# A change to a kernel

A Trainium2 kernel in Tile for eight cores. Each change is traced through the code before it is run; then its result is given, and at the end why.

## The inputs

From the reference program:

~~~python
kernel_name = 'mk_seq_postln_d1_jaxref_r4_d4c86f'
_drawn_inputs = setup_float32
def setup_float32(seed: int=0):
    np.random.seed(seed)
    _w = jnp.asarray
    def _L0_attn_setup():
        import jax, jax.numpy as jnp
        import numpy as np
        B, T, D = (2, 512, 1024)
        H = 32
        HKV = 1
        HD = D // H
        key = jax.random.key(0)
        ks = jax.random.split(key, 9)
        s = lambda fan_in: 1.0 / np.sqrt(fan_in)
        return {'x': jax.random.normal(ks[0], (B, T, D), dtype=jnp.float32), 'wq_w': jax.random.normal(ks[1], (H * HD, D), dtype=jnp.float32) * s(D), 'wq_b': jax.random.normal(ks[2], (H * HD,), dtype=jnp.float32) * 0.02, 'wk_w': jax.random.normal(ks[3], (HKV * HD, D), dtype=jnp.float32) * s(D), 'wk_b': jax.random.normal(ks[4], (HKV * HD,), dtype=jnp.float32) * 0.02, 'wv_w': jax.random.normal(ks[5], (HKV * HD, D), dtype=jnp.float32) * s(D), 'wv_b': jax.random.normal(ks[6], (HKV * HD,), dtype=jnp.float32) * 0.02, 'wo_w': jax.random.normal(ks[7], (D, H * HD), dtype=jnp.float32) * s(H * HD), 'wo_b': jax.random.normal(ks[8], (D,), dtype=jnp.float32) * 0.02}
    _L0_attn_in = _L0_attn_setup()
    def _L0_ffn_setup():
        import jax, jax.numpy as jnp
        import numpy as np
        FP8_MAX = 448.0
        EPS = 1e-12
        key = jax.random.key(0)
        kx, kw = jax.random.split(key)
        x = jax.random.normal(kx, (8, 512, 1024), dtype=jnp.float32)
        weight = jax.random.normal(kw, (1024, 1024), dtype=jnp.float32) * 0.02
        return {'x': x, 'weight': weight}
    _L0_ffn_in = _L0_ffn_setup()
    _d = {'L0_attn_x': _L0_attn_in['x'], 'L0_attn_wq_w': _L0_attn_in['wq_w'], 'L0_attn_wq_b': _L0_attn_in['wq_b'], 'L0_attn_wk_w': _L0_attn_in['wk_w'], 'L0_attn_wk_b': _L0_attn_in['wk_b'], 'L0_attn_wv_w': _L0_attn_in['wv_w'], 'L0_attn_wv_b': _L0_attn_in['wv_b'], 'L0_attn_wo_w': _L0_attn_in['wo_w'], 'L0_attn_wo_b': _L0_attn_in['wo_b'], 'L0_ffn_weight': _L0_ffn_in['weight']}
    _x0 = _d['L0_attn_x']
    _d['L0_attn_x'] = jax.random.normal(jax.random.fold_in(jax.random.key(0), 1), (2, 2048, 1024), dtype=_x0.dtype)
    del _x0
    return _d
def setup_float32(seed=0):
    import zlib
    import numpy as np
    out = dict(_drawn_inputs(seed))
    spreads = {}
    factors = {'L0_attn_wq_b': 31.818, 'L0_attn_wk_b': 64.0, 'L0_attn_wo_b': 3.015}
    for name, (base, spread) in spreads.items():
        noise = np.random.default_rng([zlib.crc32(name.encode()), seed]).standard_normal(out[name].shape)
        drawn = base * np.exp(spread * noise) if base else spread * noise
        out[name] = jnp.asarray(drawn.astype(out[name].dtype))
    for name, factor in factors.items():
        out[name] = (out[name] * factor).astype(out[name].dtype)
    return out
def setup_inputs():
    return {k: jnp.asarray(v).astype(jnp.bfloat16) for k, v in setup_float32(0).items()}
~~~

## The kernel

This version passes the check below. Parts that the changes do not touch are left out, as marked.

~~~python
from concourse import bass, mybir
from concourse.libnrt import PhysicalAddress, get_dma_mask_from_physical
from concourse.replica_groups import logical_to_physical_core_id
BF = mybir.dt.bfloat16
F32 = mybir.dt.float32
ACTF = mybir.ActivationFunctionType
ALU = mybir.AluOpType
ENG = mybir.EngineType
AX = mybir.AxisListType
D, H, HD, NT = 1024, 32, 32, 512
EPS = 1e-5
PE_NS = 1 / 1.95
TILES = [3, 1, 0, 2]
ALL8 = [list(range(8))]
NEG = -1e30
SAFE_SCORE = 76.0
def input_shard_spec():
    eight = ("core_a", "core_b", "hbm")
    return {"L0_attn_x": ("core_a", None, None),
            "L0_attn_wo_w": (None, eight)}
def kernel(tc, ins, outs):
    nc = tc.nc
    PSUM = bass.MemoryType.PSUM
    with tc.tile_pool(name="const", bufs=1) as cp, \
         tc.tile_pool(name="pt", bufs=5) as ptp, \
         tc.tile_pool(name="work", bufs=2) as wp, \
         tc.tile_pool(name="ps_s", bufs=2, space=PSUM) as ps_s, \
         tc.tile_pool(name="ps_a", bufs=1, space=PSUM) as ps_a, \
         tc.tile_pool(name="ps_m", bufs=1, space=PSUM) as ps_m, \
         tc.manual_schedule(engines={ENG.PE, ENG.Activation, ENG.DVE, ENG.Pool, ENG.SP}):
        body(tc, nc, ins, outs[0], cp, ptp, wp, ps_s, ps_a, ps_m)
def body(tc, nc, ins, out, cp, ptp, wp, ps_s, ps_a, ps_m):
    startup = tc.tile_pool(name="startup", bufs=1)
# ... lines 34 to 40 left out
    def after(dma, dep, why):
        tc.add_manual_dep(dma.ins, dep.ins.name,
                          mybir.DependencyInfo(mybir.DependencyClass.Sync, mybir.DependencyReason.DATA), reason=why)
    pid_s = nc.sync.partition_id()
    c_s = nc.sync.snap(pid_s % 4)
    wkvn = sp.tile([64, D], BF, name="wkvn")
# ... lines 47 to 49 left out
    xnat = sp.tile([128, 4, D], BF, name="xnat")
# ... lines 51 to 53 left out
    wqn = sp.tile([128, 3, D], BF, name="wqn")
    nc.sync.dma_start(out=wqn[:, 0:2, :], in_=wq[0:256, :].rearrange("(h p) d -> p h d", p=128))
    nc.sync.dma_start(out=wqn[:, 2, :], in_=wq[bass.ds(pid_s * 128, 128), :])
    bnat = sp.tile([32, 128], BF, name="bnat")
    ident = cp.tile([128, 128], BF, name="ident")
    hsel = cp.tile([128, 4], BF, name="hsel")
    nrm = cp.tile([128, 16], F32, name="nrm")
    nc.vector.memset(hsel[:], 0.0)
    for g in range(4):
        nc.vector.memset(hsel[32 * g:32 * g + 32, g:g + 1], 1.0)
    ones = cp.tile([128, 128], BF, name="ones")
    nc.vector.memset(ones[:], 1.0)
    nc.vector.memset(ident[:], 1.0)
    nc.vector.memset(bnat[:], 0.0)
    row = lambda b: b[:].rearrange("(o p) -> o p", o=1)
    nc.scalar.dma_start(out=bnat[16:17, 32:64], in_=row(bv))
    nc.scalar.dma_start(out=bnat[0:8, :], in_=bq[:].rearrange("(h p) -> h p", p=128))
    nc.scalar.dma_start(out=bnat[8:16, :], in_=bo[:].rearrange("(h p) -> h p", p=128))
    nc.scalar.preload_act_table_set("natural_log_exp_and_others")
    nc.gpsimd.affine_select(out=ident[:], in_=ident[:], pattern=[[-1, 128]], compare_op=ALU.is_equal,
                            fill=0.0, base=0, channel_multiplier=1)
    m4 = sp.tile([32, 4, 128], BF, name="m4")
    nc.vector.memset(m4[:], 1.0)
    nc.gpsimd.affine_select(out=m4[:].rearrange("j c (e i) -> j c e i", e=4),
                            in_=m4[:].rearrange("j c (e i) -> j c e i", e=4),
                            pattern=[[1, 4], [-1, 4], [-4, 32]], compare_op=ALU.is_ge,
                            fill=0.0, base=0, channel_multiplier=4)
    pd = [cp.tile([128, 4, 4, 4, 128], BF, name=f"pd{i}") for i in range(2)]
    def zero_pd(eng, i):
        for e in range(1, 4):
            eng.memset(pd[i][:, e, :, :, 0:32 * e], 0.0)
# ... lines 85 to 88 left out
    msel = sp.tile([32, 128], BF, name="msel")
    nc.vector.tensor_copy(msel[:], m4[:, bass.ds(c_v, 1), :].rearrange("j o p -> j (o p)"))
    warm = ps_s.tile([128, 512], F32, name="warm", tag="s")
    def warmup(n):
        for i in range(n):
            for k in range(4):
                nc.tensor.matmul(warm[:, k * 128:(k + 1) * 128], ones[:], ones[:], start=True, stop=True)
    warmup(8)
    wkvT = sp.tile([128, 8, 64], BF, name="wkvT")
    biasT = cp.tile([128, 32], F32, name="biasT")
    mask = cp.tile([128, 32], BF, name="mask")
    pt = ps_a.tile([128, 8, 64], BF, name="tpa", tag="a")
# ... lines 101 to 104 left out
    xT = sp.tile([128, 8, NT], BF, name="xT")
    kvl = sp.tile([64, NT], BF, name="kvl")
    pkv = ps_m.tile([64, 512], F32, name="pkv", tag="m")
    tps = []
    def kv_mm(a):
        cs = slice(a * 128, (a + 1) * 128)
        for d in range(8):
            nc.tensor.matmul(pkv[:, cs], wkvT[:, d, :], xT[:, d, cs], start=(d == 0), stop=(d == 7))
    tp1 = ps_s.tile([128, 3, 8, 128], BF, name="tp", tag="s")
    tp2 = None
    for a in range(4):
        if a == 3:
            tp2 = ps_s.tile([128, 3, 8, 128], BF, name="tp2", tag="s")
# ... lines 118 to 127 left out
        if a == 3:
            pt = ps_a.tile([128, 64], BF, name="tpb", tag="a")
# ... lines 130 to 135 left out
    wqTl = sp.tile([128, 3, 8, 128], BF, name="wqTl")
    tq = [ps_a.tile([128, 8, 128], BF, name="tpq", tag="a")[:], tp2[:, 1, :, :], tp2[:, 2, :, :]]
# ... lines 138 to 141 left out
    wqT = sp.tile([128, 8, 8, 128], BF, name="wqT")
    kva = sp.tile([64, 8, NT], BF, name="kva")
    with tc.collective(replica_groups=ALL8, shared_outs=[wqT[:], kva[:]], sems=2) as cc:
        s0, s1 = cc.sems
        i0 = cc.remote_dma_broadcast_einops(kva[:], kvl[:], remote_sem=s0, repeat="R p f -> S p R f")
        i1 = cc.remote_dma_broadcast_einops(wqT[:].rearrange("p r d h -> p r (d h)"),
                                            wqTl[:, 2, :, :].rearrange("p d h -> p (d h)"),
                                            remote_sem=s1, repeat="R p f -> S p R f")
        cc.wait_inc(s0, i0, acquire=[kva[:]])
        cc.wait_inc(s1, i1, acquire=[wqT[:]])
    qT = cp.tile([128, 8, NT], BF, name="qT")
    xbT = cp.tile([128, 8, NT], BF, name="xbT")
    kT = cp.tile([128, 16, 4, 32], BF, name="kT")
    vT = sp.tile([32, 16, 4, 32], BF, name="vT")
    vv = cp.tile([128, 16, 33], BF, name="vv")
    nc.vector.memset(vv[:, :, 32:33], 1.0)
    def pieces(mms, per, hold):
        out_, cur, cols, first = [], [], 0, True
        for i, (c, f) in enumerate(mms):
            cur.append(f)
            cols += c
            if cols >= per or i == len(mms) - 1:
                lastp = i == len(mms) - 1
                out_.append((cols * PE_NS, first, hold if lastp else 0, (lambda fs=cur: [f() for f in fs])))
                cur, cols, first = [], 0, False
        return out_
    def run(items):
        for it in items:
            it[3]()
    tail = [None]
    def mtile(shape, dtype, name):
        if tail[0] is None:
            return ps_m.tile(shape, dtype, name=name, tag="m")
        tail[0] += 1
        return (ps_m, ps_s, ps_s)[tail[0] % 3].tile(shape, dtype, name=name, tag="mss"[tail[0] % 3])
    def wq_l(h, d):
        return wqTl[:, h, d, :] if h < 2 else wqT[:, h, d, :]
    def qa_items(h0, nh, alt=False):
        st = {}
        cs = slice(TILES[0] * 128, TILES[0] * 128 + 128)
        def mm(k, d):
            if k == 0 and d == 0:
                st["pq"] = ps_a.tile([128, nh, 128], F32, name="pq", tag="a") if alt else mtile([128, nh, 128], F32, "pq")
            nc.tensor.matmul(st["pq"][:, k, :], wq_l(h0 + k, d), xT[:, d, cs], start=(d == 0), stop=(d == 7))
            if k == nh - 1 and d == 7:
                nc.vector.tensor_tensor(qT[:, h0:h0 + nh, cs], st["pq"][:],
                                        biasT[:, h0:h0 + nh].unsqueeze(2).to_broadcast([128, nh, 128]), op=ALU.add)
        return pieces([(128, lambda k=k, d=d: mm(k, d)) for k in range(nh) for d in range(8)], 512, 600)
    def qb_items(h):
        st = {}
        lo, hi = (0, 384) if TILES[0] == 3 else (128, 512)
        def mm(d):
            if d == 0:
                st["pq"] = mtile([128, 384], F32, "pq")
            nc.tensor.matmul(st["pq"][:], wq_l(h, d), xT[:, d, lo:hi], start=(d == 0), stop=(d == 7))
            if d == 7:
                nc.vector.tensor_scalar(qT[:, h, lo:hi], st["pq"][:], biasT[:, h:h + 1], None, op0=ALU.add)
        return pieces([(384, lambda d=d: mm(d)) for d in range(8)], 384, 600)
    woT = cp.tile([128, 8, D], BF, name="woT")
    def wo_items():
        st = {}
        def tr(d):
            if d == 0:
                st["p"] = mtile([128, 8, 128], BF, "tpo")
            nc.tensor.transpose(st["p"][:, d, :], won[:, d, :], ident[:])
            if d == 7:
                woS = sp.tile([128, D], BF, name="woS")
                woC = sp.tile([128, D], BF, name="woC")
                sm = sp.tile([128, 2], F32, name="wsum")
                nc.vector.tensor_copy(woS[:], st["p"][:].rearrange("p d h -> p (d h)"))
                nc.vector.reduce_sum(sm[:, 0:1], woS[:], axis=AX.X)
                nc.vector.tensor_scalar(sm[:, 1:2], sm[:, 0:1], 1.0 / D, None, op0=ALU.mult)
                nc.vector.tensor_scalar(woC[:], woS[:], sm[:, 1:2], None, op0=ALU.subtract)
                with tc.collective(replica_groups=ALL8, shared_outs=[woT[:]], sems=1) as cc:
                    (recv,) = cc.sems
                    inc = cc.remote_dma_broadcast_einops(woT[:], woC[:], remote_sem=recv, repeat="R p f -> S p R f")
                    cc.wait_inc(recv, inc, acquire=[woT[:]])
        return pieces([(128, lambda d=d: tr(d)) for d in range(8)], 512, 900)
    def xmean_pre(eng=None):
        for o in range(8):
            nc.gpsimd.tensor_scalar(xbT[:, o, :], xT[:, o, :], biasT[:, 8 + o:9 + o], None, op0=ALU.add)
        xs = sp.tile([128, NT], F32, name="xs")
        nc.gpsimd.tensor_tensor(xs[:], xbT[:, 0, :], xbT[:, 1, :], op=ALU.add)
        for o in range(2, 8):
            nc.gpsimd.tensor_tensor(xs[:], xs[:], xbT[:, o, :], op=ALU.add)
        xs16 = sp.tile([128, 2, NT], BF, name="xs16")
        nc.gpsimd.tensor_copy(xs16[:, 0, :], xs[:])
        nc.gpsimd.tensor_tensor(xs16[:, 1, :], xs[:], xs16[:, 0, :], op=ALU.subtract)
        return xs16
    def xmean_items():
        def f():
            p = mtile([128, 512], F32, "pk")
            for k in range(2):
                nc.tensor.matmul(p[:], ones[:, 0:128], xs16[:, k, :], start=(k == 0), stop=(k == 1))
            xm = sp.tile([128, NT], BF, name="xm")
            nc.vector.tensor_scalar(xm[:], p[:], 1.0 / D, None, op0=ALU.mult)
            for o in range(8):
                nc.gpsimd.tensor_tensor(xbT[:, o, :], xbT[:, o, :], xm[:], op=ALU.subtract)
        return [(525.0, True, 900, f)]
    delayed = []
    now = [0]
    def delay(n, f):
        delayed.append((now[0] + n, f))
    def post_items(t, A, again=False):
        last = t == TILES[-1] and not again
        qs = slice(t * 128, (t + 1) * 128)
        st = {}
        hsplit = 6 if last else 8
        def tr(h):
            if h == 0:
                st["AT"] = wp.tile([128, 8, 128], BF, name="AT", tag="AT")
            if h in (0, hsplit):
                st["h0"] = h
                st["p"] = mtile([128, 8, 128], BF, "tpt")
            nc.tensor.transpose(st["p"][:, h - st["h0"], :], A[:, h * 128:(h + 1) * 128], ident[:])
            if h == 7:
                trdone.add(t)
            if h in (hsplit - 1, 7):
                nc.vector.tensor_copy(st["AT"][:, st["h0"]:h + 1, :], st["p"][:, 0:h + 1 - st["h0"], :])
        def wom(ob, k, h, h0, h1):
            o = ob * 4 + k
            if k == 0 and h == h0:
                st["p"] = mtile([128, 4, 128], F32, "pk")
                if ob == 0 and h1 == 8:
                    st["hT"] = wp.tile([128, 8, 128], BF, name="hT", tag="hT")
                    st["hs"] = wp.tile([128, 8, 128], BF, name="hs", tag="hs")
            nc.tensor.matmul(st["p"][:, k, :], woT[:, h, o * 128:(o + 1) * 128], st["AT"][:, h, :],
                             start=(h == h0), stop=(h == h1 - 1))
            if k == 3 and h == h1 - 1:
                os = slice(ob * 4, ob * 4 + 4)
                if h1 < 8:
                    if ob == 0:
                        st["hP"] = sender["lp"].tile([128, 8, 128], F32, name="hP")
                    nc.vector.tensor_tensor(st["hP"][:, os, :], st["p"][:], xbT[:, os, qs], op=ALU.add)
                    return
                hT, hs = st["hT"], st["hs"]
                nc.vector.tensor_tensor(hT[:, os, :], st["p"][:], st["hP"][:, os, :] if last else xbT[:, os, qs],
                                        op=ALU.add)
                if last:
                    nc.scalar.activation(hs[:, os, :], hT[:, os, :], ACTF.Square)
                else:
                    nc.gpsimd.tensor_tensor(hs[:, os, :], hT[:, os, :], hT[:, os, :], op=ALU.mult)
        def half(n, i):
            hT = st["hT"]
            if i == 0:
                st["p%d" % n] = mtile([128, 512], F32, "pk")
                if n == 0:
                    if not last:
                        st["u"] = wp.tile([128, D], F32, name="u", tag="u")
                    st["bs"] = wp.tile([128, 2, 6], F32, name="bs", tag="bs")
                    st["s"] = wp.tile([128, 8], F32, name="sm", tag="sm")
# ... lines 293 to 307 left out
        def stats():
            ps = mtile([128, 1], F32, "pst")
            for d in range(8):
                nc.tensor.matmul(ps[:], st["hs"][:, d, :], ones[:, 0:1], start=(d == 0), stop=(d == 7))
            nc.vector.tensor_scalar(st["s"][:, 0:1], ps[:], 1.0 / D, EPS, op0=ALU.mult, op1=ALU.add)
        def fin():
            s = st["s"]
            mv = wp.tile([128, 2], F32, name="mv", tag="mv")
            nc.vector.bn_aggr(mv[:], st["bs"][:])
            nc.vector.scalar_tensor_tensor(s[:, 1:2], s[:, 0:1], EPS, mv[:, 1:2], op0=ALU.mult, op1=ALU.add)
            def act():
                nc.scalar.activation(s[:, 2:3], s[:, 1:2], ACTF.Ln)
                nc.scalar.activation(s[:, 3:4], s[:, 2:3], ACTF.Exp, scale=-0.5)
                y = wp.tile([128, D], BF, name="y", tag="y")
                if last:
                    nc.vector.scalar_tensor_tensor(s[:, 4:5], mv[:, 0:1], -1.0, s[:, 3:4], op0=ALU.mult, op1=ALU.mult)
                    nc.vector.tensor_scalar(y[:, 0:512], st["p0"][:], mv[:, 0:1], s[:, 3:4],
                                            op0=ALU.subtract, op1=ALU.mult)
                    nc.scalar.activation(y[:, 512:1024], st["p1"][:], ACTF.Identity, bias=s[:, 4:5], scale=s[:, 3:4])
                    send(y, t * 128, 2)
                else:
                    nc.vector.tensor_scalar(y[:], st["u"][:], mv[:, 0:1], s[:, 3:4], op0=ALU.subtract, op1=ALU.mult)
                    resend(y, t * 128) if again else send(y, t * 128, 1)
            delay(0 if last else 2, act)
        trs = lambda h0, h1: pieces([(128, lambda h=h: tr(h)) for h in range(h0, h1)], 512, 600)
        wos = lambda ob, h0, h1: pieces([(128, lambda k=k, h=h: wom(ob, k, h, h0, h1)) for k in range(4)
                                         for h in range(h0, h1)], 512, 700)
        ffn = lambda n: pieces([(512 if i < 8 else 128, lambda i=i: half(n, i)) for i in range(12)], 512, 1300)
        if last:
            early = trs(0, 6) + wos(0, 0, 6) + wos(1, 0, 6)
            order = [(0, 0, 4), (1, 0, 4), (0, 4, 12), (1, 4, 12)]
            ff = [(0.0, False, 0, lambda n=n, a=a, b=b: [half(n, i) for i in range(a, b)]) for n, a, b in order]
            return early, trs(6, 8) + wos(0, 6, 8) + wos(1, 6, 8) + ff + [(0.0, False, 0, stats), (0.0, False, 0, fin)]
        return [], (trs(0, 8) + wos(0, 0, 8) + wos(1, 0, 8) + ffn(0) + [(8 * 25.0, True, 400, stats)] + ffn(1)
                    + [(0.0, False, 0, fin)])
    sender = {}
    def open_sends():
        late = sender["pool"] = tc.tile_pool(name="late", bufs=1)
        lp = sender["lp"] = late.__enter__()
        land = []
        for i, t in enumerate(TILES):
            if i < 2:
                land.append(nc.dram_tensor(f"land{i}", [8, 128, D], BF)[:].rearrange("r p d -> p r d"))
            else:
                land.append(lp.tile([128, 8, D], BF, name=f"ya{i}")[:])
        sender["land"] = land
        nall = sender["nall"] = lp.tile([128, 8, 2], F32, name="nall")
        sender["cm"] = tc.collective(replica_groups=ALL8, shared_outs=land + [nall[:]], sems=len(TILES) + 2)
        cc = sender["cc"] = sender["cm"].__enter__()
        sender["n"] = 0
        sender["sem"] = 1
        inc = cc.remote_dma_broadcast_einops(nall[:], sender["r"][:], remote_sem=cc.sems[0], repeat="R p f -> S p R f")
        cc.wait_inc(cc.sems[0], inc, acquire=[nall[:]])
    def close_sends():
        sender["cm"].__exit__(None, None, None)
        redo()
        sender["pool"].__exit__(None, None, None)
    def send(y, j0, parts):
        if "cc" not in sender:
            while "r" not in sender:
                do_fill(fill.pop(0))
            startup.__exit__(None, None, None)
            open_sends()
        cc, i = sender["cc"], sender["n"]
        sender["n"] += 1
        w = D // parts
        land = [(sender["land"][i][:, :, k * w:(k + 1) * w], y[:, k * w:(k + 1) * w]) for k in range(parts)]
        sems = [cc.sems[sender["sem"] + k] for k in range(parts)]
        sender["sem"] += parts
        for arm in tc.SwitchCoreId([ENG.Pool]):
            rank = arm.logical % 8
            phys = [logical_to_physical_core_id(arm.logical - rank + r, arm.node_id_4, trn_type="TRN2")
                    for r in range(8)]
            masks = [get_dma_mask_from_physical(phys[r], phys[0]) for r in range(8)]
            if rank:
                to = PhysicalAddress.from_phys(phys[0], node_id=arm.node_id_4)
                for (ya, yy), recv in zip(land, sems):
                    cc.remote_dma(ya[:, rank, :], yy, remote_sem=recv, pid=to.pnc, routing_id=to.rid,
                                  dma_engine_mask=masks[rank])
            else:
                for (ya, _), recv in zip(land, sems):
                    cc.wait_inc(recv, sum(bin(m).count("1") for m in masks[1:]), acquire=[ya])
        with tc.If(pid_s == 0):
            o = [out[b].rearrange("(j c) d -> j c d", c=4)[j0:j0 + 128, :, :] for b in range(2)]
            for k, (ya, yy) in enumerate(land):
                nc.sync.dma_start(out=o[0][:, 0:1, k * w:(k + 1) * w], in_=yy.unsqueeze(1))
            for k, (ya, yy) in enumerate(land):
                nc.sync.dma_start(out=o[0][:, 1:4, k * w:(k + 1) * w], in_=ya[:, 1:4, :])
                nc.sync.dma_start(out=o[1][:, :, k * w:(k + 1) * w], in_=ya[:, 4:8, :])
    def spread(dst, p0, n0, n1):
        src = kva[p0:p0 + 32, bass.ds(b_v * 4, 4), n0 * 32:n1 * 32].rearrange("p e (n i) -> p n e i", i=32)
        return nc.vector.tensor_copy(dst[:, n0:n1, :, :], src)
    spreads = [spread(kT[32 * g:32 * g + 32], 0, 0, 2) for g in range(4)]
    first_spread = spreads[0]
    run(qa_items(0, 2))
    for g in range(4):
        spread(kT[32 * g:32 * g + 32], 0, 2, 16)
    spread(vT[:], 32, 0, 16)
    wfn = cp.tile([128, 8, D], BF, name="wfn")
    won = sp.tile([128, 8, 128], BF, name="won")
    dma = nc.sync.dma_start(out=won[:], in_=wo[:, :].rearrange("(k p) c -> p k c", p=128))
    after(dma, first_spread, "let the exchanges go first")
    for i in range(4):
        nc.sync.dma_start(out=wfn[:, 2 * i:2 * i + 2, :],
                          in_=wf[256 * i:256 * (i + 1), :].rearrange("(k p) n -> p k n", p=128))
    zero_pd(nc.gpsimd, 1)
    xs16 = xmean_pre()
    units = []
    avgroups = []
    def full_units(t, o):
        ids = []
        for m in range(2 * t):
            ids.append([])
            for g in range(4):
                ids[-1].append(len(units))
                units.append(dict(kind=("f",), t=t, g=g, w=512, hg=2 * o + 1,
                                  mm=[(2 * m + k, 2 * o, 2, t * 128, 128, k * 256) for k in range(2)]))
        return ids
    pdn = [0]
    def diag_units(t, pr):
# ... lines 428 to 430 left out
        for e, parts in ((0, ((0, 0),)), (1, ((1, 0),)), (2, ((2, 0), (3, 256)))):
            for g in range(4):
                for ee, _ in parts:
                    ids.setdefault(ee, []).append(len(units))
                units.append(dict(kind=("d", e, buf, pr, t), t=t, g=g, w=[512, 384, 384][e], hg=4 * pr + 3,
                                  parts=parts,
# ... lines 437 to 454 left out
    def emit_s(tr):
        s = ps_s.tile([128, 3, 512], F32, name="s", tag="s")
        for k in range(2):
            for si, ui in enumerate(tr):
                U = units[ui]
                if k < len(U["mm"]):
                    kb, h0, nh, q0, w, off = U["mm"][k]
                    g = U["g"]
                    nc.tensor.matmul(s[:, si, off:off + nh * w], kT[32 * g:32 * g + 32, kb, :, :].rearrange("p c i -> p (c i)"),
                                     qT[32 * g:32 * g + 32, h0:h0 + nh, q0:q0 + w], start=True, stop=True)
        return s
    SC = float(HD) ** -0.5
    masks = []
    def emit_exp(tr, s):
        p = None
        ns = 0.0
        i = 0
        while i < len(tr):
            U = units[tr[i]]
# ... lines 474 to 476 left out
            if U["kind"][0] == "f":
                if p is None:
                    p = ptp.tile([128, 3, 512], BF, name="p", tag="p")
                nc.scalar.activation(p[:, i:j, :], s[:, i:j, :], ACTF.Exp, scale=SC)
                for a in range(i, j):
                    units[tr[a]]["loc"] = (p, a)
                ns += (j - i) * 512 / 1.2 + 51
            else:
                buf = U["kind"][2]
                g0 = U["g"]
                for ee, off in U["parts"]:
# ... lines 488 to 492 left out
                    dm = dst[:, :, :, 32 * ee:32 * ee + 32].rearrange("p n h q -> p (n h) q")
                    masks.append((dm, 4 * (j - i)))
                    ns += (j - i) * 4 * w / 1.2 + 51
            i = j
        return ns
    avt = {}
    At = {}
    posts = {}
    trdone = set()
    def emit_av(G):
        t, o = G["t"], G["o"]
        if G["first"]:
            avt[0] = ps_a.tile([128, 8, 33], F32, name="av", tag="a")
            if o == 0:
                k = TILES.index(t)
                while k >= 2 and TILES[k - 2] not in trdone:
                    do_fill(fill.pop(0))
                At[t] = wp.tile([128, D], BF, name="A", tag="A")
        a = avt[0]
        q = G["q"]
        lst = []
        if q[0] == "f":
            for k in range(2):
                for g in range(4):
                    p, sl = units[q[2][g]]["loc"]
                    for hl in range(2):
                        lst.append((hl * 4 + g, 2 * q[1] + k, p[:, sl, (k * 2 + hl) * 128:(k * 2 + hl) * 128 + 128]))
        else:
            e, buf = q[1], q[2]
            for g in range(4):
                for hl in range(2):
                    lst.append((hl * 4 + g, 4 * t + e, pd[buf][:, e, g, (o % 2) * 2 + hl, :]))
        for i, (h, kb, lhs) in enumerate(lst):
            nc.tensor.matmul(a[:, h, :], lhs, vv[:, kb, :], start=G["first"] and i == 0, stop=G["last"],
                             skip_group_check=True)
        if G["last"]:
            evac_av(t, o, a)
            if o == 2:
                posts[t] = post_items(t, At[t])
                if t == TILES[-1]:
                    fill.append((300.0, True, 500, flag))
                fill.extend(posts[t][0])
            if o == 3:
                fill.extend(posts[t][1])
        return len(lst) * 25.0
    def evac_av(t, o, a):
        rc = wp.tile([128, 8], F32, name="rc", tag="rc")
        nc.vector.reciprocal(rc[:], a[:, :, 32])
        nc.vector.tensor_tensor(At[t][:, o * 256:(o + 1) * 256].rearrange("p (h e) -> p h e", e=32), a[:, :, 0:32],
                                rc[:].unsqueeze(2).to_broadcast([128, 8, 32]), op=ALU.mult)
    def norm_items(c, src, n):
        st = {}
        def sq():
            st["s"] = wp.tile([128, 512], BF, name="sq", tag="sq")
            nc.gpsimd.tensor_tensor(st["s"][:, 0:n], src, src, op=ALU.mult)
        def mm():
            p = mtile([128, n // 32], F32, "nps")
            for i in range(n // 128):
                nc.tensor.matmul(p[:, 4 * i:4 * i + 4], st["s"][:, i * 128:(i + 1) * 128], hsel[:],
                                 start=True, stop=True)
            nc.vector.reduce_max(nrm[:, c:c + 1], p[:], axis=AX.X)
        return (0.0, False, 0, sq), (n // 128 * 25.0, True, 150, mm)
    def norm_max():
        r = cp.tile([128, 2], F32, name="nr")
        nc.vector.reduce_max(r[:, 0:1], nrm[:, 0:4], axis=AX.X)
        nc.vector.reduce_max(r[:, 1:2], nrm[:, 4:14], axis=AX.X)
        sender["r"] = r
    def flag():
        nall = sender["nall"]
        r = wp.tile([128, 2], F32, name="nr", tag="nr")
        rb = wp.tile([128, 2], BF, name="nrb", tag="nrb")
        nc.vector.reduce_max(r[:], nall[:].rearrange("p r k -> p k r"), axis=AX.X)
        nc.vector.tensor_scalar(rb[:], r[:], 1.03, None, op0=ALU.mult)
        p = mtile([1, 2, 128], F32, "nps")
        for i in range(2):
            nc.tensor.matmul(p[:, i, :], rb[:, i:i + 1], ident[:], start=True, stop=True)
        m = wp.tile([1, 4], F32, name="nm", tag="nm")
        fl = cp.tile([1, 1], mybir.dt.int32, name="flag")
        nc.vector.reduce_max(m[:, 0:2], p[:], axis=AX.X)
        nc.vector.tensor_tensor(m[:, 2:3], m[:, 0:1], m[:, 1:2], op=ALU.mult)
        nc.vector.tensor_scalar(m[:, 3:4], m[:, 2:3], SAFE_SCORE * SAFE_SCORE * HD, None, op0=ALU.is_gt)
        nc.vector.tensor_copy(fl[:], m[:, 3:4])
        sender["flag"] = fl
    def redo():
        need = nc.values_load(sender["flag"][0:1, 0:1], min_val=0, max_val=1)
        with tc.If(need == 1):
            for t in TILES:
                At[t] = wp.tile([128, D], BF, name="A", tag="A")
                exact(t, range(4))
                _, items = post_items(t, At[t], again=True)
                run(items)
                for _, f in delayed:
                    f()
                delayed.clear()
    def resend(y, j0):
        ya = sender["land"][2]
        with tc.collective(replica_groups=ALL8, shared_outs=[ya], sems=1) as cc:
            (recv,) = cc.sems
            inc = cc.remote_dma_broadcast_einops(ya, y[:], remote_sem=recv, repeat="R p f -> S p R f")
            cc.wait_inc(recv, inc, acquire=[ya])
        with tc.If(pid_s == 0):
            for b in range(2):
                nc.sync.dma_start(out=out[b].rearrange("(j c) d -> j c d", c=4)[j0:j0 + 128, :, :],
                                  in_=ya[:, 4 * b:4 * b + 4, :])
    def exact(t, octets):
        qs = slice(t * 128, (t + 1) * 128)
        mn = wp.tile([128, 4, 128], BF, name="mn", tag="mn", bufs=1)
# ... lines 600 to 604 left out
        mx = wp.tile([128, 4, 32], F32, name="mx", tag="mx", bufs=1)
        nc.vector.memset(mx[:], 0.0)
        for h in range(8 * octets[0], 8 * octets[-1] + 8):
            g = slice(32 * (h % 4), 32 * (h % 4) + 32)
            for ch in range(t + 1):
                p = ps_m.tile([128, 4, 128], F32, name="xs", tag="m")
# ... lines 611 to 619 left out
        negm = wp.tile([128, 32], BF, name="negm", tag="negm", bufs=1)
        mT = wp.tile([128, 128], BF, name="mT", tag="mT", bufs=1)
        nc.vector.tensor_scalar(negm[:], mx[:, 0, :], -1.0, None, op0=ALU.mult)
        nc.vector.memset(mT[:], 0.0)
        p = ps_m.tile([32, 128], BF, name="xm", tag="m")
        nc.tensor.transpose(p[:], negm[:], ident[:])
        nc.vector.tensor_copy(mT[0:32, :], p[:])
        for o in octets:
            a = ps_a.tile([128, 8, 33], F32, name="xa", tag="a")
            for m in range(2 * t + 2):
                for g in range(4):
                    p = ps_m.tile([128, 2, 2, 128], F32, name="xp", tag="m")
# ... lines 632 to 635 left out
                    for k in range(2):
                        for hl in range(2):
                            h = (2 * o + hl) * 4 + g
                            nc.tensor.matmul(p[:, k, hl, :], ident[:, h:h + 1].to_broadcast([128, 128]), mT[:],
                                             start=False, stop=False, skip_group_check=True)
                            e = 2 * m + k - 4 * t
                            if e >= 0:
                                nc.tensor.matmul(p[:, k, hl, :], ident[:], mn[:, e, :], start=False, stop=False,
                                                 skip_group_check=True)
                    px = wp.tile([128, 4, 128], BF, name="px", tag="px")
                    nc.scalar.activation(px[:], p[:].rearrange("p k h q -> p (k h) q"), ACTF.Exp, scale=SC)
                    for k in range(2):
                        for hl in range(2):
                            nc.tensor.matmul(a[:, hl * 4 + g, :], px[:, 2 * k + hl, :], vv[:, 2 * m + k, :],
                                             start=m == 0 and g == 0 and k == 0 and hl == 0, stop=m == 2 * t + 1,
                                             skip_group_check=True)
            evac_av(t, o, a)
    fill = []
    qdone = {TILES[0]: 1}
    def qmark(t, h):
        def f():
            qdone[t] = h
        return (0.0, False, 0, f)
    t0 = slice(TILES[0] * 128, TILES[0] * 128 + 128)
    kn = [norm_items(c, kT[:, 4 * c:4 * c + 4, :, :].rearrange("p n c i -> p (n c i)"), 512) for c in range(4)]
    qn = [norm_items(4 + c, qT[:, 4 * c:4 * c + 4, t0], 512) for c in range(2)]
    lo = 0 if TILES[0] == 3 else 128
    rn = [norm_items(6 + h, qT[:, h, lo:lo + 384], 384) for h in range(8)]
    fill.extend(qa_items(2, 2) + [qmark(TILES[0], 3)] + qa_items(4, 4) + [qmark(TILES[0], 7)])
    fill.extend(wo_items())
    for h in range(8):
        fill.extend(qb_items(h) + [qmark(-1, h)])
        if h == 2:
            fill.extend(xmean_items())
    ns = kn + qn + rn
    for i in range(len(ns) + 1):
        if i < len(ns):
            fill.append(ns[i][0])
        if i:
            fill.append(ns[i - 1][1])
    fill.append((0.0, False, 0, norm_max))
    clk = dict(pe=0.0, dve=0.0, misc=0.0, av=0.0, open=0)
    def on_dve(ready, cost):
        clk["dve"] = max(clk["dve"], ready) + cost
        return clk["dve"]
    def do_fill(it):
        c, need, hold, f = it
        if need:
            clk["pe"] = max(clk["pe"], clk["misc"])
            clk["open"] = 1
        f()
        if hold:
            clk["open"] = 0
        clk["pe"] += c
        if hold:
            clk["misc"] = on_dve(clk["pe"] + 250, min(hold, 650)) + 100
            clk["dve"] += max(0, hold - 650)
    def need_q(tr):
        for u in tr:
            t, h = units[u]["t"], units[u]["hg"]
            while qdone.get(t if t == TILES[0] else -1, -1) < h:
                do_fill(fill.pop(0))
    N = len(triples)
    stiles = {0: emit_s(triples[0]), 1: emit_s(triples[1])}
    pv = ps_m.tile([128, 16, 32], BF, name="pv", tag="m")
# ... lines 701 to 709 left out
    def av_start(G):
        if any(u not in pready for u in G["q"][-1]):
            return None
        r = max(pready[u] for u in G["q"][-1])
        return max(r, clk["av"]) if G["first"] else r
    def do_av():
        G = avq.pop(0)
        clk["pe"] = max(clk["pe"], av_start(G))
        clk["pe"] += emit_av(G)
        if G["last"]:
            clk["av"] = on_dve(clk["pe"] + 250, 500) + 100
    for t in range(N):
        now[0] = t
        tr = triples[t]
        for u in tr:
            tof[u] = t
        if any(units[u]["kind"][0] == "f" for u in tr):
            while len({tof[u] for G in avq if G["q"][0] == "f" for u in G["q"][-1] if u in tof and tof[u] != t}) >= 5:
                do_av()
        act_end = max(act_end, sready[t] + 230) + emit_exp(tr, stiles.pop(t))
        for f in [f for k, f in delayed if k <= t]:
            f()
        delayed[:] = [(k, f) for k, f in delayed if k > t]
        limit = act_end + 750
        while True:
            G = avq[0] if avq else None
            st = av_start(G) if G else None
            late = st is not None and min(G["q"][-1]) <= (triples[t - 2][-1] if t >= 2 else -1)
            can_av = st is not None and st <= clk["pe"] + 60 and clk["pe"] + 400 <= limit
            can_fill = bool(fill) and not (fill[0][1] and clk["misc"] > clk["pe"] + 60) and clk["pe"] + fill[0][0] <= limit
            if can_av and (late or not can_fill):
                do_av()
            elif can_fill:
                do_fill(fill.pop(0))
            else:
                nxt = [v for v in (st, clk["misc"] if fill else None) if v is not None and clk["pe"] < v < act_end - 300]
                if not nxt:
                    break
                clk["pe"] = min(nxt)
        done = act_end + 200
        for dm, n in masks:
            nc.vector.tensor_tensor(dm, dm, mask[:].unsqueeze(1).to_broadcast([128, n, 32]), op=ALU.mult)
            done = on_dve(act_end + 150, 70 + n * 17) + 100
        masks.clear()
        for u in tr:
            pready[u] = done
        if t + 2 < N:
            need_q(triples[t + 2])
            clk["pe"] = max(clk["pe"], act_end + 150) + 108
            stiles[t + 2] = emit_s(triples[t + 2])
            clk["pe"] += 263
            sready[t + 2] = clk["pe"]
            clk["pe"] += 108
    while avq:
        emit_av(avq.pop(0))
    tail[0] = 0
    while fill or delayed:
        if fill:
            fill.pop(0)[3]()
        now[0] += 1
        for f in [f for k, f in delayed if k <= now[0]]:
            f()
        delayed[:] = [(k, f) for k, f in delayed if k > now[0]]
    close_sends()
~~~

## The check

Each version is built for the chip and then run in the instruction-level simulator with its race detector on. The run must end, and the outputs must be finite and agree with the reference within bounds. A version can fail by a data race, a semaphore race, a deadlock, NaN or inf, wrong values, a read of memory that it has not written, or a refusal by the build. The simulator fills memory that was never written with NaN and refuses most reads of bytes that still belong to an earlier tile. Tile gives a tile its slot at its first write; tiles of one tag take their slots in the order in which the code first writes them, while other ready work may be reordered; a deadlock over slots is found when the kernel is built.

## Change 1, to the kernel above

~~~diff
--- before.py
+++ after.py
@@ -57,7 +57,6 @@
     bnat = sp.tile([32, 128], BF, name="bnat")
     ident = cp.tile([128, 128], BF, name="ident")
     hsel = cp.tile([128, 4], BF, name="hsel")
-    nrm = cp.tile([128, 16], F32, name="nrm")
     nc.vector.memset(hsel[:], 0.0)
     for g in range(4):
         nc.vector.memset(hsel[32 * g:32 * g + 32, g:g + 1], 1.0)
@@ -217,9 +216,10 @@
                     inc = cc.remote_dma_broadcast_einops(woT[:], woC[:], remote_sem=recv, repeat="R p f -> S p R f")
                     cc.wait_inc(recv, inc, acquire=[woT[:]])
         return pieces([(128, lambda d=d: tr(d)) for d in range(8)], 512, 900)
-    def xmean_pre(eng=None):
+    xst = []
+    def xmean_pre():
         for o in range(8):
-            nc.gpsimd.tensor_scalar(xbT[:, o, :], xT[:, o, :], biasT[:, 8 + o:9 + o], None, op0=ALU.add)
+            nc.vector.tensor_scalar(xbT[:, o, :], xT[:, o, :], biasT[:, 8 + o:9 + o], None, op0=ALU.add)
         xs = sp.tile([128, NT], F32, name="xs")
         nc.gpsimd.tensor_tensor(xs[:], xbT[:, 0, :], xbT[:, 1, :], op=ALU.add)
         for o in range(2, 8):
@@ -227,9 +227,10 @@
         xs16 = sp.tile([128, 2, NT], BF, name="xs16")
         nc.gpsimd.tensor_copy(xs16[:, 0, :], xs[:])
         nc.gpsimd.tensor_tensor(xs16[:, 1, :], xs[:], xs16[:, 0, :], op=ALU.subtract)
-        return xs16
+        xst.append(xs16)
     def xmean_items():
         def f():
+            xs16 = xst[0]
             p = mtile([128, 512], F32, "pk")
             for k in range(2):
                 nc.tensor.matmul(p[:], ones[:, 0:128], xs16[:, k, :], start=(k == 0), stop=(k == 1))
@@ -254,8 +255,6 @@
                 st["h0"] = h
                 st["p"] = mtile([128, 8, 128], BF, "tpt")
             nc.tensor.transpose(st["p"][:, h - st["h0"], :], A[:, h * 128:(h + 1) * 128], ident[:])
-            if h == 7:
-                trdone.add(t)
             if h in (hsplit - 1, 7):
                 nc.vector.tensor_copy(st["AT"][:, st["h0"]:h + 1, :], st["p"][:, 0:h + 1 - st["h0"], :])
         def wom(ob, k, h, h0, h1):
@@ -324,7 +323,7 @@
                     nc.vector.tensor_scalar(y[:, 0:512], st["p0"][:], mv[:, 0:1], s[:, 3:4],
                                             op0=ALU.subtract, op1=ALU.mult)
                     nc.scalar.activation(y[:, 512:1024], st["p1"][:], ACTF.Identity, bias=s[:, 4:5], scale=s[:, 3:4])
-                    send(y, t * 128, 2)
+                    send(y, t * 128, 4)
                 else:
                     nc.vector.tensor_scalar(y[:], st["u"][:], mv[:, 0:1], s[:, 3:4], op0=ALU.subtract, op1=ALU.mult)
                     resend(y, t * 128) if again else send(y, t * 128, 1)
@@ -352,19 +351,18 @@
                 land.append(lp.tile([128, 8, D], BF, name=f"ya{i}")[:])
         sender["land"] = land
         nall = sender["nall"] = lp.tile([128, 8, 2], F32, name="nall")
-        sender["cm"] = tc.collective(replica_groups=ALL8, shared_outs=land + [nall[:]], sems=len(TILES) + 2)
+        sender["cm"] = tc.collective(replica_groups=ALL8, shared_outs=land + [nall[:]], sems=len(TILES) + 4)
         cc = sender["cc"] = sender["cm"].__enter__()
         sender["n"] = 0
         sender["sem"] = 1
-        inc = cc.remote_dma_broadcast_einops(nall[:], sender["r"][:], remote_sem=cc.sems[0], repeat="R p f -> S p R f")
-        cc.wait_inc(cc.sems[0], inc, acquire=[nall[:]])
+        norm_squares()
     def close_sends():
         sender["cm"].__exit__(None, None, None)
         redo()
         sender["pool"].__exit__(None, None, None)
     def send(y, j0, parts):
         if "cc" not in sender:
-            while "r" not in sender:
+            while qdone.get(-1, -1) < 7:
                 do_fill(fill.pop(0))
             startup.__exit__(None, None, None)
             open_sends()
@@ -411,7 +409,6 @@
         nc.sync.dma_start(out=wfn[:, 2 * i:2 * i + 2, :],
                           in_=wf[256 * i:256 * (i + 1), :].rearrange("(k p) n -> p k n", p=128))
     zero_pd(nc.gpsimd, 1)
-    xs16 = xmean_pre()
     units = []
     avgroups = []
     def full_units(t, o):
@@ -498,16 +495,22 @@
     avt = {}
     At = {}
     posts = {}
-    trdone = set()
+    lastq = []
     def emit_av(G):
         t, o = G["t"], G["o"]
         if G["first"]:
             avt[0] = ps_a.tile([128, 8, 33], F32, name="av", tag="a")
             if o == 0:
-                k = TILES.index(t)
-                while k >= 2 and TILES[k - 2] not in trdone:
-                    do_fill(fill.pop(0))
-                At[t] = wp.tile([128, D], BF, name="A", tag="A")
+                if TILES.index(t) < 2:
+                    At[t] = wp.tile([128, D], BF, name="A", tag="A")
+                else:
+                    while "cc" not in sender:
+                        if fill:
+                            do_fill(fill.pop(0))
+                        for _, f in delayed:
+                            f()
+                        delayed.clear()
+                    At[t] = sender["lp"].tile([128, D], BF, name=f"A{t}")
         a = avt[0]
         q = G["q"]
         lst = []
@@ -529,34 +532,41 @@
             evac_av(t, o, a)
             if o == 2:
                 posts[t] = post_items(t, At[t])
-                if t == TILES[-1]:
-                    fill.append((300.0, True, 500, flag))
-                fill.extend(posts[t][0])
+                lastq.extend(posts[t][0])
             if o == 3:
-                fill.extend(posts[t][1])
+                (lastq if t == TILES[-1] else fill).extend(posts[t][1])
+                if t == TILES[2]:
+                    fill.extend(norm_items())
         return len(lst) * 25.0
     def evac_av(t, o, a):
         rc = wp.tile([128, 8], F32, name="rc", tag="rc")
         nc.vector.reciprocal(rc[:], a[:, :, 32])
         nc.vector.tensor_tensor(At[t][:, o * 256:(o + 1) * 256].rearrange("p (h e) -> p h e", e=32), a[:, :, 0:32],
                                 rc[:].unsqueeze(2).to_broadcast([128, 8, 32]), op=ALU.mult)
-    def norm_items(c, src, n):
+    def norm_squares():
+        nsq = sender["nsq"] = sender["lp"].tile([128, 12, 512], BF, name="nsq")
+        for c in range(4):
+            k = kT[:, 4 * c:4 * c + 4, :, :].rearrange("p n c i -> p (n c i)")
+            nc.gpsimd.tensor_tensor(nsq[:, c, :], k, k, op=ALU.mult)
+        for h in range(8):
+            nc.gpsimd.tensor_tensor(nsq[:, 4 + h, :], qT[:, h, :], qT[:, h, :], op=ALU.mult)
+    def norm_items():
         st = {}
-        def sq():
-            st["s"] = wp.tile([128, 512], BF, name="sq", tag="sq")
-            nc.gpsimd.tensor_tensor(st["s"][:, 0:n], src, src, op=ALU.mult)
-        def mm():
-            p = mtile([128, n // 32], F32, "nps")
-            for i in range(n // 128):
-                nc.tensor.matmul(p[:, 4 * i:4 * i + 4], st["s"][:, i * 128:(i + 1) * 128], hsel[:],
+        def mm(c):
+            if c == 0:
+                st["p"] = mtile([128, 12, 4, 4], F32, "nps")
+            for i in range(4):
+                nc.tensor.matmul(st["p"][:, c, i, :], sender["nsq"][:, c, i * 128:(i + 1) * 128], hsel[:],
                                  start=True, stop=True)
-            nc.vector.reduce_max(nrm[:, c:c + 1], p[:], axis=AX.X)
-        return (0.0, False, 0, sq), (n // 128 * 25.0, True, 150, mm)
-    def norm_max():
-        r = cp.tile([128, 2], F32, name="nr")
-        nc.vector.reduce_max(r[:, 0:1], nrm[:, 0:4], axis=AX.X)
-        nc.vector.reduce_max(r[:, 1:2], nrm[:, 4:14], axis=AX.X)
-        sender["r"] = r
+            if c == 11:
+                r = cp.tile([128, 2], F32, name="nr")
+                f = lambda lo, hi: st["p"][:, lo:hi, :, :].rearrange("p c i g -> p (c i g)")
+                nc.vector.reduce_max(r[:, 0:1], f(0, 4), axis=AX.X)
+                nc.vector.reduce_max(r[:, 1:2], f(4, 12), axis=AX.X)
+                cc, nall = sender["cc"], sender["nall"]
+                inc = cc.remote_dma_broadcast_einops(nall[:], r[:], remote_sem=cc.sems[0], repeat="R p f -> S p R f")
+                cc.wait_inc(cc.sems[0], inc, acquire=[nall[:]])
+        return [(400.0, c == 0, 400 if c == 8 else 0, lambda c=c: [mm(c + i) for i in range(4)]) for c in (0, 4, 8)]
     def flag():
         nall = sender["nall"]
         r = wp.tile([128, 2], F32, name="nr", tag="nr")
@@ -656,24 +666,13 @@
         def f():
             qdone[t] = h
         return (0.0, False, 0, f)
-    t0 = slice(TILES[0] * 128, TILES[0] * 128 + 128)
-    kn = [norm_items(c, kT[:, 4 * c:4 * c + 4, :, :].rearrange("p n c i -> p (n c i)"), 512) for c in range(4)]
-    qn = [norm_items(4 + c, qT[:, 4 * c:4 * c + 4, t0], 512) for c in range(2)]
-    lo = 0 if TILES[0] == 3 else 128
-    rn = [norm_items(6 + h, qT[:, h, lo:lo + 384], 384) for h in range(8)]
     fill.extend(qa_items(2, 2) + [qmark(TILES[0], 3)] + qa_items(4, 4) + [qmark(TILES[0], 7)])
     fill.extend(wo_items())
+    fill.append((0.0, False, 0, xmean_pre))
     for h in range(8):
         fill.extend(qb_items(h) + [qmark(-1, h)])
-        if h == 2:
+        if h == 6:
             fill.extend(xmean_items())
-    ns = kn + qn + rn
-    for i in range(len(ns) + 1):
-        if i < len(ns):
-            fill.append(ns[i][0])
-        if i:
-            fill.append(ns[i - 1][1])
-    fill.append((0.0, False, 0, norm_max))
     clk = dict(pe=0.0, dve=0.0, misc=0.0, av=0.0, open=0)
     def on_dve(ready, cost):
         clk["dve"] = max(clk["dve"], ready) + cost
@@ -736,6 +735,10 @@
             st = av_start(G) if G else None
             late = st is not None and min(G["q"][-1]) <= (triples[t - 2][-1] if t >= 2 else -1)
             can_av = st is not None and st <= clk["pe"] + 60 and clk["pe"] + 400 <= limit
+            if not fill and lastq:
+                fill.append(lastq.pop(0))
+                while lastq and not lastq[0][1]:
+                    fill.append(lastq.pop(0))
             can_fill = bool(fill) and not (fill[0][1] and clk["misc"] > clk["pe"] + 60) and clk["pe"] + fill[0][0] <= limit
             if can_av and (late or not can_fill):
                 do_av()
@@ -762,12 +765,28 @@
             clk["pe"] += 108
     while avq:
         emit_av(avq.pop(0))
+    def group(q):
+        g = [q.pop(0)]
+        while q and not q[0][1]:
+            g.append(q.pop(0))
+        return g
+    while clk["open"]:
+        do_fill(fill.pop(0))
     tail[0] = 0
-    while fill or delayed:
-        if fill:
-            fill.pop(0)[3]()
-        now[0] += 1
-        for f in [f for k, f in delayed if k <= now[0]]:
-            f()
-        delayed[:] = [(k, f) for k, f in delayed if k > now[0]]
+    flagged = False
+    step = 0
+    while fill or lastq or delayed:
+        for q in (lastq, fill):
+            if q:
+                run(group(q))
+            now[0] += 1
+            for f in [f for k, f in delayed if k <= now[0]]:
+                f()
+            delayed[:] = [(k, f) for k, f in delayed if k > now[0]]
+        step += 1
+        if step == 4:
+            flag()
+            flagged = True
+    if not flagged:
+        flag()
     close_sends()
~~~

### Trace

1. The diff, hunk by hunk:
 - `nrm` (64 B in `cp`) goes.
 - `xmean_pre` puts its eight bias adds on VectorE and hands `xs16` over through `xst`.
 - `trdone` goes.
 - The last `send` has 4 parts, and the collective has `len(TILES) + 4` semaphores.
 - `open_sends` calls `norm_squares()` in place of the `nall` broadcast; `send` waits on `qdone` instead of `"r"`.
 - The `xmean_pre()` call leaves the straight code and becomes a fill item.
 - `At` for the third and fourth tiles comes from `late`, after a forced drain.
 - The last tile's items go to `lastq`; `norm_items` follow tile 0's post.
 - Norms use `nsq` (12 KiB) and one PSUM tile [128,12,4,4].
 - The fill order changes; `xmean_items` follows h == 6.
 - The main loop feeds `lastq` into an empty `fill`.
 - The tail alternates groups of two queues and calls `flag()` at step 4.

2. `xmean_pre`. Is `xst[0]` filled before its read? The order in `fill` is `wo_items`, `xmean_pre`, qb 0..6, `xmean_items`, qb 7; every consumer pops from the front. The adds read bf16 SBUF with an fp32 [128,1] scalar and write bf16 SBUF, which is legal on VectorE. `xs` and `xs16` come from `sp`, so `startup` must still be open. The exit waits for `while qdone.get(-1, -1) < 7`, and `qmark(-1, 7)` comes after both items. Closed.

3. Semaphores. `sender["sem"]` starts at 1. Three one-part sends take 1, 2, 3 and the four-part send takes 4..7; index 0 is the norm exchange. That is 8, and `len(TILES) + 4` is 8. If the last tile is sent before tile 0, it takes 3..6 and tile 0 takes 7, alike on every core. With parts 4, w = 256 and slices 0, 256, 512, 768 cover D. Each of the semaphores 1 to 7 has one `wait_inc`, on rank 0, for the mask bits of seven senders.

4. `norm_squares` reads all of kT and qT. Who wrote qT's columns? `qa_items` writes columns 384..511 for all heads (TILES[0] is 3), and `qb_items` columns 0..383 for h = 0..7. The loop on `qdone[-1]` reaching 7 precedes `open_sends`, and the qa items stand before qb. kT is spread earlier. All operands are SBUF, so GpSimd may take them.

5. Space. `late` holds ya2 and ya3 (32 KiB), nsq 12, hP 4, A0 and A2 4, about 52 KiB. The printed startup tiles it replaces include wqT 16, xT 8, xnat 8, kva 8, wqn 6, wqTl 6, vT 4, woS and woC 4, more than 60 KiB. The `sq` tag and `nrm` disappear from the others. No shortage follows.

6. The drain in `emit_av`. Can it spin for ever? When tile 0's first group is emitted, tile 3's AV groups are done and its whole post is in `fill` or behind it. Items run in order, `fin` puts `act` in `delayed`, the next line runs it, and `send` opens `cc`. For tile 2 `cc` exists already. `avt[0]` is not written before the drain ends, and fill items take `ps_m`, so the one `ps_a` slot is not caught. The matmuls emitted there for tile 3 need its finished A, `woT`, `xbT` and `wfn`, and nothing of tile 0's.

7. Removed waits. `trdone` kept a third A tile from being emitted ahead of the transposes that free its `A` slot. The first two tiles now own the two slots, and tiles 0 and 2 have `A0` and `A2`. In `redo`, `At[t] = wp.tile(...)` rotates the two slots with items run at once, after the sends.

8. `norm_items`. Each matmul is lhsT [128,128] and hsel [128,4] to [128,4], start and stop both true. The tile is 12·16·4 = 768 B, within one bank. By the Trainium skill's PSUM page, `first_mm` clears bits and not data, so 48 single writes in one bank keep each other's results. c = 0, 4, 8 call mm(c..c+3); c == 11 reduces 0:4 and 4:12. Only the first item has need true, so the three form one group and no other `m` tile comes between.

9. Does the norm exchange deadlock? On each core it follows the same sends. Its source `r` depends on PE and VectorE work and on Pool squares issued earlier. Rank 0 waits first for the tile sends of others, and those need nothing from its norm broadcast. No cycle.

10. `lastq`. Can the last tile's p0 and p1 meet in the single `ps_m` slot? That needs `posts[t][1]` to run while `tail[0]` is None. The last AV group needs the last triple's units, and `pready[u] = done` is set at the end of iteration N-1, so it is emitted in `while avq:`. Its items are thus in the tail only. There `group` takes wos(1,6,8), four ff items, stats and fin together: `mtile` slots X, X+1 (p0), X+2 (p1), X+3 = X for pst, X being evacuated into hT. `act` runs right after, before the other queue. Closed.

11. `while clk["open"]: do_fill(fill.pop(0))`. A group moves whole from `lastq`, and each ends with a hold, so an open group still has items in `fill`. No empty pop.

12. `flag()` at step 4 reads `nall`. Is the broadcast always emitted before it? Nothing tests this; it rests on how much of `fill` is left. Groups behind tile 0's AV are trs, wos0, wos1, ffn0, stats, ffn1 with fin, norm: seven. Four tail steps run four of them, so flag precedes the norm group only if wos1 or an earlier group is still unstarted at the tail.

13. An estimate. One post costs 0.53 + 4.2 + 4.7 + 0.2, about 9.65 us. At tile 0's first AV the drain has finished tile 3's post, so tile 1's and tile 0's posts and 1.2 us of norm remain: 20.5 us. Tile 0 has 24 units (8 triples), tile 2 has 64 + 24 = 88 (about 29). A full triple takes about 1331 ns on ScalarE; PE takes 479 for scores and 300 for AV, leaving 550. A diagonal triple leaves about 250. That gives 21·550 + 16·250, about 15.6 us. Left over: about 5 us, more with waits on `misc`.

14. Five microseconds left means an open ffn0, finished by the `open` loop, then stats, ffn1, norm: norm at step 3, flag at step 4. Eight microseconds means wos1 open, then norm as the fourth group, still before `flag()` in the same step. Beyond about 8.3 us the read would come first. The lines of `diag_units` and `emit_exp` that settle the exact times are left out.

15. If `fill` and `lastq` end sooner, `if not flagged: flag()` covers it. `sender["flag"]` exists before `close_sends` calls `redo`. A second flag cannot occur, since step equals 4 once.

16. Interleaved tags in the tail: AT, hT, hs, bs, sm, mv and y have two slots each, and only tiles 0 and 2 are live. Each mtile group is evacuated before the other queue continues.

17. Weighing. No certain fault was found. The riskiest new access is flag's read of `nall`; the line that serves it is `if step == 4:` against a remaining queue estimated at three or four groups. Should that fail, it is an unwritten read. The forecast is a pass, with moderate confidence.

Verdict before the run: it passes the check (chance of passing: 62 in 100).

### Result

The version read memory that it had not written, or went out of bounds.

~~~text
concourse.bass_interp.WorkerFailure: Worker process crashed during simulation: 1 (exit code 1), 2 (exit code 1), 5 (exit code 1), 6 (exit code 1), 7 (exit code 1), 8 (exit code 1)
Worker 1 raised RuntimeError: Attempt to read data for sbuf tensor nall_2107 (id: 103) accessed memory that's potentially conflicting with
- wqTl_320 (line 135, id: 22)
(The other workers' errors are in this exception's `raised`, and on stderr.)
~~~

## Trying a fix

Step 12 names this fault: `flag()` reads `nall` while the norm broadcast, its first write, may still be in `fill`. In the message the bytes of `nall_2107` (id 103) still count as those of `wqTl_320` (id 22, line 135). `if step == 4:` must also require the issued exchange.

~~~diff
--- before.py
+++ after.py
@@ -567,4 +567,5 @@
                 inc = cc.remote_dma_broadcast_einops(nall[:], r[:], remote_sem=cc.sems[0], repeat="R p f -> S p R f")
                 cc.wait_inc(cc.sems[0], inc, acquire=[nall[:]])
+                sender["r"] = r
         return [(400.0, c == 0, 400 if c == 8 else 0, lambda c=c: [mm(c + i) for i in range(4)]) for c in (0, 4, 8)]
     def flag():
@@ -785,5 +786,5 @@
             delayed[:] = [(k, f) for k, f in delayed if k > now[0]]
         step += 1
-        if step == 4:
+        if step >= 4 and not flagged and "r" in sender:
             flag()
             flagged = True
~~~

`sender["r"]` is set only after the broadcast and its `wait_inc`, so every read of `nall` in `flag()` follows its first write in program order. The loop empties `fill`, so the last `flag()` also comes after it, and before `redo`. No tile or semaphore is added. A later flag shifts the `mtile` rotation by whole evacuated groups. What remains is a second fault hidden so far in the late sends or the exact path, which seems less likely than a pass. Chance of passing: 82 in 100.

The patched version passed the check.

The pass confirms that `flag()` was emitted ahead of the norm group in the failing build, and the patch, not run on a chip, cures it. It keeps the late norm exchange and the four-part send. It gives up the fixed place of `flag()`: where the norm group runs at step 4 or later, `flag()` follows in that same step, with little work between the exchange and its read. Queueing `flag` some groups behind `norm_items()` would be another place to mend.

## Why change 1 failed

`acquire=` binds only accesses that come later in the program: a read emitted before the `wait_inc` gets no wait for the peers' pushes. Before the change `open_sends` issued the broadcast and its `wait_inc` together, and `flag` was queued only when the last tile's posts were made, after the sends had been opened.

A chip would be harmed: nothing orders the read after the peers' pushes, so the maximum could come from leftover bytes and the choice to redo could be wrong (not run).

The trace in hindsight. Step 12 asked the right question and found the ordering untested. Steps 13 and 14 then closed it with a timing estimate: "That gives 21·550 + 16·250, about 15.6 us. Left over: about 5 us". It assumed that the idle PE time could be filled with tile 0's and tile 1's items, without simulating the `misc` and `limit` tests of `can_fill`, while step 14 itself put the threshold at about 8.3 us.

The printed code showed that `if step == 4:` does not mention the norm group, and step 12's own list puts that group seventh. Only items already taken in the main loop could bring it within four.

Step 9 says rank 0 "waits first for the tile sends of others"; by default `wait_inc` holds no engine, so rank 0's later copies out of `ya` wait and its norm broadcast does not, though the absence of a cycle stands. Step 17 named the failing access and the kind of failure, yet forecast a pass. The patched version replaces the estimate with a test that the exchange has been issued.

To carry over. When a change moves a receive and its `acquire=` into a queued work item, check that each reader is emitted after that item, by a condition on the item itself or by the reader's place behind it in the same in-order queue; a fixed step count that holds only by a timing estimate does not order them.
